# A change to a kernel

A Trainium2 kernel in Tile for eight cores. Each change is traced through the code before it is run; then its result is given, and at the end why.

## The inputs

From the reference program:

~~~python
kernel_name = 'mk_macaron_d1_jaxref_r4_05bff1'
~~~

The reference program's inputs, by name, type and shape, before any split over the cores:

~~~text
L0_attn_x: bfloat16 [2, 2048, 256]
L0_attn_Wp: bfloat16 [256, 40]
L0_attn_bp: bfloat16 [40]
L0_attn_Wv: bfloat16 [256, 256]
L0_attn_Wo: bfloat16 [256, 256]
L0_ffn_attn_nw: bfloat16 [256]
L0_ffn_attn_nb: bfloat16 [256]
L0_ffn_wg: bfloat16 [256, 8]
L0_ffn_inter_w: bfloat16 [8, 256, 1024]
L0_ffn_inter_b: bfloat16 [8, 1024]
L0_ffn_output_w: bfloat16 [8, 1024, 256]
L0_ffn_output_b: bfloat16 [8, 256]
L0_ffn_res_inter_w: bfloat16 [256, 1024]
L0_ffn_res_inter_b: bfloat16 [1024]
L0_ffn_res_output_w: bfloat16 [1024, 256]
L0_ffn_res_output_b: bfloat16 [256]
L0_ffn_res_coef: bfloat16 [256, 2]
~~~

## The kernel

This version passes the check below. Parts that the changes do not touch are left out, as marked.

~~~python
import concourse.bass as bass
import concourse.tile as tile
from concourse import mybir
from concourse.replica_groups import get_cc_xor_peer_info
F32 = mybir.dt.float32
F16 = mybir.dt.float16
BF16 = mybir.dt.bfloat16
I32 = mybir.dt.int32
U32 = mybir.dt.uint32
ALU = mybir.AluOpType
ACT = mybir.ActivationFunctionType
AX = mybir.AxisListType
GROUPS = [list(range(8))]
CORES = ("core_a", "core_b", "hbm")
def input_shard_spec():
    return {
        "L0_attn_x": (None, CORES, None),
        "L0_ffn_inter_w": (CORES, None, None),
        "L0_ffn_inter_b": (CORES, None),
        "L0_ffn_output_w": (CORES, None, None),
        "L0_ffn_output_b": (CORES, None),
    }
class Kernel:
    def __init__(self, tc, ins, outs):
        self.tc, self.nc, self.ins, self.out = tc, tc.nc, ins, outs[0]
    def constants(self, cp):
# ... lines 27 to 30 left out
        self.xbf = cp.tile([128, 4, 256], BF16, name="xbf")
        self.wgc = cp.tile([128, 2, 10], BF16, name="wgc_bf")
        self.colb = cp.tile([128, 20], BF16, name="colb")
        def column(lo, n, name, eng):
            src = ins[name][:] if len(ins[name].shape) == 1 else ins[name][0, :]
            eng.dma_start(out=self.colb[:, lo:lo + n], in_=src.rearrange("(k p) -> p k", p=128))
        nc.sync.dma_start(out=self.xbf[:, 0:2, :], in_=xv[0])
# ... lines 38 to 43 left out
        def load(name, shape, src, late=False):
            t = cp.tile(shape, BF16, name=name)
            if late:
                late_loads.append((t, src))
            else:
                nc.sync.dma_start(out=t[:], in_=src)
            return t
        def load_late(lo, hi):
            for t, src in late_loads[lo:hi]:
                first = t[0:1, 0:1] if len(t.shape) == 2 else t[0:1, 0, 0:1]
                nc.gpsimd.memset(first, 0.0)
                nc.sync.dma_start(out=t[:], in_=src)
        self.load_late = load_late
        column(12, 8, "L0_ffn_res_inter_b", nc.sync)
        self.rw1 = load("rw1", [128, 2, 1024], ins["L0_ffn_res_inter_w"].rearrange("(k p) n -> p k n", p=128))
        column(4, 8, "L0_ffn_inter_b", nc.sync)
        self.ew1 = load("ew1", [128, 2, 1024], ins["L0_ffn_inter_w"].rearrange("o (k p) n -> p (o k) n", p=128), late=True)
        self.ew2 = load("ew2", [128, 8, 256], ins["L0_ffn_output_w"].rearrange("o (k p) n -> p (o k) n", p=128), late=True)
        self.eb2 = load("eb2", [128, 256], ins["L0_ffn_output_b"][0, :].partition_broadcast(128), late=True)
        self.wv = load("wv", [128, 2, 256], ins["L0_attn_Wv"].rearrange("(k p) n -> p k n", p=128), late=True)
        self.wp = load("wp", [128, 2, 40], ins["L0_attn_Wp"].rearrange("(k p) n -> p k n", p=128), late=True)
        self.bp = load("bp", [128, 40], ins["L0_attn_bp"][:].partition_broadcast(128), late=True)
        self.rw2 = load("rw2", [128, 8, 256], ins["L0_ffn_res_output_w"].rearrange("(k p) n -> p k n", p=128), late=True)
        self.rb2 = load("rb2", [128, 256], ins["L0_ffn_res_output_b"][:].partition_broadcast(128), late=True)
        self.wo = load("wo", [128, 2, 256], ins["L0_attn_Wo"].rearrange("(k p) n -> p k n", p=128), late=True)
        ones = cp.tile([128, 128], F32, name="ones")
        nc.gpsimd.memset(ones[:], 1.0)
        def tile(name, shape, dt=F32, fill=None):
            t = cp.tile(shape, dt, name=name)
            if fill is not None:
                nc.gpsimd.memset(t[:], fill)
            return t
        def select(name, dt, op):
            t = tile(name, [128, 128], dt)
            nc.gpsimd.affine_select(out=t[:], in_=ones[:], compare_op=op, fill=0.0, base=0, pattern=[[1, 128]], channel_multiplier=-1)
            return t
        def ramp(ap, step, n, base=0, mult=0):
            nc.gpsimd.iota(ap, pattern=[[step, n]], base=base, channel_multiplier=mult, allow_small_or_imprecise_dtypes=True)
        self.fill = cp.tile([128, 512], BF16, name="fill")
        nc.vector.memset(self.fill[:], 0.5)
        self.idb = select("idb", BF16, ALU.is_equal)
        self.half = tile("half", [128, 4], fill=-0.5)
        self.epsr = tile("epsr", [128, 2], fill=1e-5)
        nc.gpsimd.memset(self.epsr[:, 1:2], 1e-17)
        self.onesb = tile("onesb", [1, 128], BF16, fill=1.0)
        self.ones256b = tile("ones256b", [128, 128], BF16, fill=1.0 / 256.0)
        onesh = tile("onesh", [128, 128], F16, fill=1.0)
        self.rev8 = tile("rev8", [128, 8])
        ramp(self.rev8[:], -1, 8, base=8)
        self.id16 = select("id16", F16, ALU.is_equal)
        self.zero = tile("zero", [32, 128], fill=0.0)
        self.io16 = tile("io16", [32, 512], F16)
        self.g1 = tile("g1", [64, 512], F16)
        self.g3 = tile("g3", [32, 512], F16)
        self.row = tile("row", [64, 130], F16)
        self.nrow = tile("nrow", [32, 130], F16)
        self.cols = tile("cols", [128, 20])
# ... lines 101 to 115 left out
        def setup_gate(ps):
            def step0():
                nc.gpsimd.tensor_copy(bcol[:], self.colb[:, 2:4].unsqueeze(2).to_broadcast([128, 2, 128]))
            def step1():
                nc.vector.tensor_tensor(out=gw[:], in0=self.wgc[:], in1=self.colb[:, 0:2].unsqueeze(2).to_broadcast([128, 2, 10]), op=ALU.mult)
            def step2():
                nc.vector.tensor_copy(self.g0h[:], gw[:])
            def step3():
                nc.vector.tensor_tensor(out=self.g0l[:], in0=gw[:], in1=self.g0h[:], op=ALU.subtract)
            def step4():
                self.pm = ps.tile([128, 2, 10], F32, name="pm", tag="po", bufs=2)
                for t, g in enumerate((self.g0h, self.g0l)):
                    for k in range(2):
                        nc.tensor.matmul(self.pm[:, 0, :], lhsT=onesh[:], rhs=g[:, k, :], start=t == 0 and k == 0, stop=t == 1 and k == 1)
                for k in range(2):
                    nc.tensor.matmul(self.pm[:, 1, :], lhsT=bcol[:, k, :], rhs=self.wgc[:, k, :], start=k == 0, stop=k == 1)
            def step5():
                nc.vector.tensor_copy(self.cols[:, 0:4], self.colb[:, 0:4])
                nc.vector.tensor_copy(self.csum[:], self.pm[:, 0, :])
                nc.vector.tensor_copy(self.bw[:], self.pm[:, 1, :])
            return step0, step1, step2, step3, step4, step5
        def centre_gate():
            nc.vector.scalar_tensor_tensor(out=gc[:], in0=self.csum[:].unsqueeze(1).to_broadcast([128, 2, 10]), scalar=-1.0 / 256.0, in1=gw[:],
                                           op0=ALU.mult, op1=ALU.add)
            nc.vector.tensor_copy(self.gh[:], gc[:])
            nc.vector.tensor_tensor(out=self.gl[:], in0=gc[:], in1=self.gh[:], op=ALU.subtract)
        self.centre_gate = centre_gate
        self.setup_gate = setup_gate
        def constants_route():
            self.id32 = select("id32", F32, ALU.is_equal)
            ramp(self.io16[:], 1, 512)
            ramp(self.g1[32:33, :], 1, 512)
        self.constants_route = constants_route
        def constants_late():
            self.upper = select("upper", F32, ALU.is_gt)
            self.upperi = select("upperi", F32, ALU.is_ge)
            nc.gpsimd.memset(self.row[32:33, :], 0.0)
            nc.gpsimd.memset(self.row[32:33, 128:129], 1.0)
            ramp(self.row[0:32, 129:130], 0, 1, mult=128)
            ramp(self.nrow[:, 129:130], 0, 1, mult=-128)
            ramp(io32[:], 1, 32)
            ramp(jcol[:], 0, 1, mult=1)
            self.ones16 = tile("ones16", [128, 1], F16, fill=1.0)
            self.upper16 = select("upper16", F16, ALU.is_gt)
        self.constants_late = constants_late
        def constants_attention():
            self.causal = select("causal", F16, ALU.is_ge)
            for d in range(5):
                nc.gpsimd.memset(wf[:, :, (1 << d):(2 << d)], sum(2.0 ** -k for k in range(d + 1, 6)) / 5.0)
            nc.gpsimd.memset(wf[:, :, 0:1], 0.0)
            for b in range(2):
                nc.gpsimd.memset(self.snd[b][:, :, :, 32:33], 1.0)
            nc.gpsimd.memset(self.kf[:, :, 0:1], 1.0)
            nc.gpsimd.memset(self.kt[:], 0.0)
            nc.gpsimd.memset(self.qt[:], 0.0)
        self.constants_attention = constants_attention
        def setup_routing():
            nc.vector.tensor_copy(self.cols[:, 4:20], self.colb[:, 4:20])
            nc.vector.tensor_copy(self.myrev[:], self.rev8[:, bass.ds(pid, 1)])
        self.setup_routing = setup_routing
        def setup_blocks():
            mp4 = tile("mp4", [32, 4])
            for b in range(2):
                nc.vector.tensor_scalar(out=mp4[:, 2 * b:2 * b + 2], in0=io32[:, bass.ds(pid * 2 + 16 * b, 2)], scalar1=jcol[:], scalar2=None, op0=ALU.is_gt)
            nc.vector.tensor_copy(self.mpre[:], mp4[:].unsqueeze(2).to_broadcast([32, 4, 128]))
        self.setup_blocks = setup_blocks
        def setup_wcol(ps):
            pw = ps.tile([128, 128], F16, name="pw", tag="sm")
            nc.tensor.transpose(pw[:], wf[:].rearrange("p a f -> p (a f)"), self.id16[:])
            nc.vector.tensor_copy(self.wcol[:], pw[:, 0:1])
        self.setup_wcol = setup_wcol
    def stat_tiles(self, sp):
        self.st = sp.tile([128, 4, 6], F32, name="st")
        self.mv = sp.tile([128, 4, 2], F32, name="mv")
        self.sq = sp.tile([128, 2, 4], F32, name="sq")
        self.rs = sp.tile([128, 2, 4], F32, name="rs")
        self.nms = sp.tile([128, 4], F32, name="nms")
        self.dum = sp.tile([128, 2], F32, name="dum")
    def bn(self, xt, i):
        self.nc.vector.bn_stats(out=self.st[:, i, :], in_=xt[:, i, :])
    def ag(self, i):
        self.nc.vector.bn_aggr(out=self.mv[:, i, :], in_=self.st[:, i, :])
    def eps(self, lo, hi, e):
        nc = self.nc
        nc.vector.tensor_scalar(out=self.sq[:, e, lo:hi], in0=self.mv[:, lo:hi, 1], scalar1=self.epsr[:, e:e + 1], scalar2=None, op0=ALU.add)
    def pow(self, lo, hi, e):
        self.nc.gpsimd.tensor_tensor(out=self.rs[:, e, lo:hi], in0=self.sq[:, e, lo:hi], in1=self.half[:, lo:hi], op=ALU.pow)
    def neg_mean(self, lo, hi, e):
        self.nc.vector.scalar_tensor_tensor(out=self.nms[:, lo:hi], in0=self.mv[:, lo:hi, 0], scalar=-1.0, in1=self.rs[:, e, lo:hi],
                                            op0=ALU.mult, op1=ALU.mult)
    def spin(self, n, cols=512):
        spun = self.pool.tile([128, 512], F32, name="spun", tag="ph", bufs=3)
        for _ in range(n):
            self.nc.tensor.matmul(spun[:, 0:cols], lhsT=self.fill[:, 0:128], rhs=self.fill[:, 0:cols], start=True, stop=True)
    def load_table(self, func):
        self.nc.scalar.activation(out=self.dum[:, 1:2], in_=self.dum[:, 0:1], func=func)
    def normed(self, z16, xt, i, e):
        self.nc.scalar.activation(out=z16[:, i, :], in_=xt[:, i, :], func=ACT.Identity, scale=self.rs[:, e, i:i + 1], bias=self.nms[:, i:i + 1])
    def send_z(self, cc, n, z16, i):
        zv = self.zall[n][:, :].rearrange("(b r i p) c -> b i p r c", b=2, r=8, p=128)
        return cc.remote_dma_broadcast_einops(zv[i // 2, i % 2], z16[:, i, :], remote_sem=self.sems[3 * n], repeat="R p c -> S p R c", exact_deps=True)
    def route(self, sp, cc, n, lg, lo, hi):
        nc = self.nc
        if lo == 0:
            self.lgs = sp.tile([128, 4, 10], F32, name="lgs")
            self.mx = sp.tile([128, 4, 2], F32, name="mx")
            self.oh = sp.tile([128, 4, 8], F32, name="oh")
            self.vme = sp.tile([128, 4], F32, name="vme")
# ... lines 224 to 227 left out
        if n == 0:
            nc.vector.tensor_tensor(out=lgs, in0=lg[:], in1=rs_all, op=ALU.mult)
        else:
            nc.vector.tensor_tensor(out=lgs, in0=lg[:], in1=self.lx[:, t, :], op=ALU.add)
            nc.vector.tensor_tensor(out=lgs, in0=lgs, in1=rs_all, op=ALU.mult)
        shift = self.gt[:] if n == 0 else self.bw[:].unsqueeze(1).to_broadcast([128, T, 10])
        nc.vector.tensor_tensor(out=lgs, in0=lgs, in1=shift, op=ALU.add)
        nc.vector.tensor_reduce(out=self.mx[:, t, 0], in_=lgs[:, :, 0:8], axis=AX.X, op=ALU.max)
# ... lines 236 to 241 left out
    def front(self, sp, pp, cc, xt):
        nc = self.nc
        z16 = sp.tile([128, 4, 256], F16, name="z16")
        xp = pp.tile([128, 2, 512], BF16, name="xp", tag="tr", bufs=2)
# ... lines 246 to 248 left out
        xs = sp.tile([128, 2, 512], BF16, name="xs")
        def half(h):
            nc.scalar.activation(out=xs[:, :, h * 256:(h + 1) * 256], in_=xp[:, :, h * 256:(h + 1) * 256], func=ACT.Copy)
        gate = self.setup_gate(pp)
        bn, ag = self.bn, self.ag
        eps, nm, pw = lambda lo, hi: self.eps(lo, hi, 1), lambda lo, hi: self.neg_mean(lo, hi, 1), lambda lo, hi: self.pow(lo, hi, 1)
        bn(xt, 0)
        ag(0)
# ... lines 257 to 280 left out
        lg = pp.tile([128, 4, 10], F32, name="lg", tag="sm")
# ... lines 282 to 291 left out
        self.gt = sp.tile([128, 4, 10], F32, name="gt")
# ... lines 293 to 297 left out
    def ffn(self, sp, pp, cc, n, xt, z16, lg, finish):
# ... lines 299 to 301 left out
        mv, rs, nms, cols = self.mv, self.rs, self.nms, self.cols
        self.route(sp, cc, n, lg, 0 if n == 0 else 2, 4)
        lgs, mx, vme = self.lgs, self.mx, self.vme
        rev = self.rev8[:].unsqueeze(1).to_broadcast([128, 4, 8])
# ... lines 306 to 312 left out
        zt = [pp.tile([128, 512], F16, name="zt", tag="tr", bufs=2) for _ in range(2)]
        for i in range(4):
            for k in range(2):
                nc.tensor.transpose(zt[k][:, i * 128:(i + 1) * 128], z16[:, i, k * 128:(k + 1) * 128], self.id16[:])
            if n == 1 and i < 3:
                self.spin(1)
        at16 = sp.tile([128, 2, 512], F16, name="at16")
        def affine(dst, src, k, eng):
            if eng is nc.scalar:
                nc.scalar.activation(out=dst, in_=src, func=ACT.Identity, scale=cols[:, k:k + 1], bias=cols[:, 2 + k:3 + k])
            else:
                nc.vector.tensor_scalar(out=dst, in0=src, scalar1=cols[:, k:k + 1], scalar2=cols[:, 2 + k:3 + k], op0=ALU.mult, op1=ALU.add)
        self.spin(3 if n == 0 else 4)
        affine(at16[:, 0, :], zt[0][:], 0, nc.scalar)
        affine(at16[:, 1, :], zt[1][:], 1, nc.vector)
# ... lines 328 to 331 left out
        hr = sp.tile([128, 8, 512], F16, name="hid")
        def res1(m):
            ph = pp.tile([128, 512], F32, name="ph", bufs=3)
            for k in range(2):
                nc.tensor.matmul(ph[:], lhsT=self.rw1[:, k, m * 128:(m + 1) * 128], rhs=at16[:, k, :], start=k == 0, stop=k == 1)
            nc.scalar.activation(out=hr[:, m, :], in_=ph[:], func=ACT.Gelu_apprx_tanh, bias=cols[:, 12 + m:13 + m])
        pos = []
        def res2(h):
            pos.append(pp.tile([128, 2, 256], F32, name="pr", tag="tr", bufs=2))
            for u in range(2):
                for k in range(8):
                    i = 2 * h + u
                    nc.tensor.matmul(pos[h][:, u, :], lhsT=hr[:, k, i * 128:(i + 1) * 128], rhs=self.rw2[:, k, :], start=k == 0, stop=k == 7)
        vflat = vall[:].rearrange("p b r i -> p (b r i)")
        vt = pp.tile([32, 128], F32, name="vt", tag="sm")
        nc.tensor.transpose(vt[:], vflat, self.id32[:])
        mt = sp.tile([32, 128], F32, name="mt")
        nc.vector.tensor_scalar(out=mt[:], in0=vt[:], scalar1=self.myrev[0:32, :], scalar2=None, op0=ALU.is_equal)
        cum = sp.tile([32, 128], F32, name="cum")
# ... lines 351 to 354 left out
        pb = pp.tile([32, 2], F32, name="pb", tag="sm")
        nc.tensor.matmul(pb[:, 0:1], lhsT=self.upper[0:32, 0:32], rhs=cum[:, 127:128], start=True, stop=True)
        nc.tensor.matmul(pb[:, 1:2], lhsT=self.upperi[0:32, 0:32], rhs=cum[:, 127:128], start=True, stop=True)
        res1(1)
        row, nrow, g1, g3 = self.row, self.nrow, self.g1, self.g3
        nc.gpsimd.tensor_scalar(out=nrow[:, 0:128], in0=cum[:], scalar1=-1.0, scalar2=0.0, op0=ALU.mult, op1=ALU.add)
        nc.vector.tensor_copy(row[0:32, 0:128], cum[:])
        nc.vector.tensor_scalar(out=g1[0:32, :], in0=self.io16[:], scalar1=pb[:, 0:1], scalar2=None, op0=ALU.is_ge)
        nc.vector.tensor_scalar(out=row[0:32, 128:129], in0=pb[:, 0:1], scalar1=-1.0, scalar2=None, op0=ALU.mult)
        nc.vector.tensor_copy(nrow[:, 128:129], pb[:, 0:1])
        nc.vector.tensor_scalar(out=g3[:], in0=self.io16[:], scalar1=pb[:, 1:2], scalar2=None, op0=ALU.is_ge)
        ct = sp.tile([128, 4], F32, name="ct")
        tok = sp.tile([128, 4], U32, name="tok")
        junk = sp.tile([128, 128], F16, name="junk")
        xe = sp.tile([128, 4, 256], F16, name="xe")
        sels = []
        for c in range(4):
            sel = pp.tile([128, 130], F32, name="sel", tag="tr" if c < 2 else "po", bufs=2)
            nc.tensor.matmul(sel[:], lhsT=g1[0:33, c * 128:(c + 1) * 128], rhs=row[0:33, :], start=True, stop=False)
            nc.tensor.matmul(sel[:], lhsT=g3[:, c * 128:(c + 1) * 128], rhs=nrow[:], start=False, stop=True)
            sels.append(sel)
            if c == 1:
# ... lines 377 to 382 left out
        for c in range(4):
            nc.gpsimd.indirect_dma_start(out=xe[:, c, :], out_offset=None, in_=zall[:, :],
                                         in_offset=bass.IndirectOffsetOnAxis(ap=tok[:, c:c + 1], axis=0))
        if n == 0:
            self.load_late(3, 99)
        oha = sp.tile([128, 8, 32], F16, name="oha")
        nc.vector.tensor_tensor(out=oha[:], in0=vflat.unsqueeze(1).to_broadcast([128, 8, 32]),
                                in1=self.rev8[:].unsqueeze(2).to_broadcast([128, 8, 32]), op=ALU.is_equal)
        oho = sp.tile([128, 4, 8], F16, name="oho")
# ... lines 392 to 400 left out
        pc = pp.tile([32, 8], F32, name="pc", tag="sm")
        for e in range(8):
            nc.tensor.matmul(pc[:, e:e + 1], lhsT=oha[:, e, :], rhs=self.ones16[:], start=True, stop=True)
        cnt = sp.tile([32, 8], F16, name="cnt")
        nc.vector.tensor_copy(cnt[:], pc[:])
# ... lines 406 to 408 left out
        ae = sp.tile([128, 2, 512], F16, name="ae")
        he = sp.tile([128, 8, 512], F16, name="hide")
        ye = sp.tile([128, 4, 256], F16, name="ye")
        def load_part(h):
            t0, T = parts[h]
            for k in range(2):
                xt_ = pp.tile([128, 256], F16, name="xet", tag="tr", bufs=2)
                for u in range(T):
                    nc.tensor.transpose(xt_[:, u * 128:(u + 1) * 128], xe[:, t0 + u, k * 128:(k + 1) * 128], self.id16[:])
                affine(ae[:, k, t0 * 128:(t0 + T) * 128], xt_[:, 0:T * 128], k, nc.scalar if k == 0 and h == 0 else nc.vector)
        def first(h, m):
            t0, T = parts[h]
            t = slice(t0 * 128, (t0 + T) * 128)
            ph = pp.tile([128, 256], F32, name="pf", tag="ph", bufs=3)
            for k in range(2):
                nc.tensor.matmul(ph[:, 0:T * 128], lhsT=self.ew1[:, k, m * 128:(m + 1) * 128], rhs=ae[:, k, t], start=k == 0, stop=k == 1)
            nc.scalar.activation(out=he[:, m, t], in_=ph[:, 0:T * 128], func=ACT.Gelu_apprx_tanh, bias=cols[:, 4 + m:5 + m])
        yv = yall[:, :].rearrange("(r i p) c -> i p r c", i=4, p=128)
        inc_y = 0
        def send_y(h):
            t0, T = parts[h]
            inc = 0
            for u in range(T):
                c = t0 + u
                nc.vector.tensor_tensor(out=ye[:, c, :], in0=pse[h][:, u, :], in1=self.eb2[:], op=ALU.add)
                inc += cc.remote_dma_broadcast_einops(yv[c], ye[:, c, :], remote_sem=s_y, repeat="R p c -> S p R c", exact_deps=True)
            return inc
        pse = {}
        def seconds(h, k):
            t0, T = parts[h]
            if k == 0:
                pse[h] = pp.tile([128, 2, 256], F32, name="po", bufs=2)
            for u in range(T):
                c = t0 + u
                nc.tensor.matmul(pse[h][:, u, :], lhsT=he[:, k, c * 128:(c + 1) * 128], rhs=self.ew2[:, k, :],
                                 start=k == 0 and u == 0, stop=k == 7, skip_group_check=True)
        pl = pp.tile([128, 4, 8], F32, name="pl", tag="sm")
        def places(lo, hi):
            for i in range(lo, hi):
                nc.tensor.matmul(pl[:, i, :], lhsT=self.upper16[:], rhs=oho[:, i, :], start=True, stop=False)
                nc.tensor.matmul(pl[:, i, :], lhsT=self.mpre[:, i, :], rhs=cnt[:], start=False, stop=True)
        load_part(0)
        places(0, 2)
# ... lines 452 to 454 left out
        lsel = sp.tile([128, 4, 8], F32, name="lsel")
        nc.vector.tensor_tensor(out=lsel[:], in0=pl[:], in1=oho[:], op=ALU.mult)
        loc = sp.tile([128, 4], F32, name="loc")
        nc.vector.tensor_reduce(out=loc[:], in_=lsel[:], axis=AX.X, op=ALU.add)
        sl = sp.tile([128, 4], F32, name="sl")
        nc.vector.tensor_scalar(out=sl[:], in0=vme[:], scalar1=-512.0, scalar2=4096.0, op0=ALU.mult, op1=ALU.add)
        slot = sp.tile([128, 4], U32, name="slot")
        nc.vector.scalar_tensor_tensor(out=slot[:], in0=loc[:], scalar=511.0, in1=sl[:], op0=ALU.min, op1=ALU.add)
        nc.vector.tensor_reduce(out=mx[:, :, 1], in_=lgs[:, :, 8:10], axis=AX.X, op=ALU.max)
        es = sp.tile([128, 4, 10], F32, name="es")
        nc.vector.tensor_tensor(out=es[:, :, 0:8], in0=lgs[:, :, 0:8], in1=mx8, op=ALU.subtract)
        nc.vector.tensor_tensor(out=es[:, :, 8:10], in0=lgs[:, :, 8:10], in1=mx[:, :, 1:2].to_broadcast([128, 4, 2]), op=ALU.subtract)
        bsc = sp.tile([128, 4, 2], F32, name="bsc")
        nc.vector.tensor_scalar(out=bsc[:, :, 0], in0=rs[:, 0, :], scalar1=0.5, scalar2=1.0, op0=ALU.mult, op1=ALU.add)
        nc.vector.scalar_tensor_tensor(out=bsc[:, :, 1], in0=mv[:, :, 0], scalar=-0.5, in1=rs[:, 0, :], op0=ALU.mult, op1=ALU.mult)
        base = sp.tile([128, 4, 256], F32, name="base")
        for i in range(4):
            nc.gpsimd.tensor_scalar(out=base[:, i, :], in0=xt[:, i, :], scalar1=bsc[:, i, 0:1], scalar2=bsc[:, i, 1:2], op0=ALU.mult, op1=ALU.add)
        for m in range(2, 27):
            if m in (5, 12):
                load_part(1 if m == 5 else 2)
            if m < 24:
                first(m // 8, m % 8)
# ... lines 478 to 483 left out
        sm = sp.tile([128, 4, 2], F32, name="sms")
# ... lines 485 to 487 left out
        hc0 = sp.tile([128, 4], F32, name="hc0")
        wm = sp.tile([128, 4], F32, name="wm")
# ... lines 490 to 505 left out
        me = sp.tile([128, 4, 256], F16, name="me")
        def mine(i):
            nc.gpsimd.indirect_dma_start(out=me[:, i, :], out_offset=None, in_=yall[:, :],
                                         in_offset=bass.IndirectOffsetOnAxis(ap=slot[:, i:i + 1], axis=0))
        for i in range(4):
# ... lines 511 to 515 left out
    def setup_lead(self, sp, pp):
        nc = self.nc
        pm = pp.tile([128, 512], F32, name="pm2", tag="ph", bufs=3)
        self.wvc = sp.tile([128, 2, 256], F16, name="wvc")
        self.wpc = sp.tile([128, 2, 40], F16, name="wpc")
        for w, o, wc, n in ((self.wp, 256, self.wpc, 40), (self.wv, 0, self.wvc, 256)):
            for k in range(2):
                nc.tensor.matmul(pm[:, o:o + n], lhsT=self.ones256b[:], rhs=w[:, k, :], start=k == 0, stop=k == 1)
        pms = sp.tile([128, 296], F32, name="pms")
        nc.scalar.activation(out=pms[:], in_=pm[:, 0:296], func=ACT.Copy)
        for w, o, wc, n in ((self.wp, 256, self.wpc, 40), (self.wv, 0, self.wvc, 256)):
            nc.gpsimd.tensor_tensor(out=wc[:], in0=w[:], in1=pms[:, o:o + n].unsqueeze(1).to_broadcast([128, 2, n]), op=ALU.subtract)
    def lead_turn(self, sp, pp, i):
        nc = self.nc
        ht = pp.tile([128, 2, 128], F16, name="ht", tag="tr", bufs=2)
        for k in range(2):
            nc.tensor.transpose(ht[:, k, :], self.h16[:, i, k * 128:(k + 1) * 128], self.id16[:])
        hts = sp.tile([128, 2, 128], F16, name="hts", bufs=4)
        nc.scalar.activation(out=hts[:], in_=ht[:], func=ACT.Copy)
        return hts
    def lead_product(self, pp, hts, apart=False):
        nc = self.nc
        pv = pp.tile([128, 512], F32, name="pv", tag="ph", bufs=3)
        pa = pp.tile([128, 40], F32, name="pa", tag="sm")[:] if apart else pv[:, 256:296]
        for k in range(2):
            nc.tensor.matmul(pa, lhsT=hts[:, k, :], rhs=self.wpc[:, k, :], start=k == 0, stop=k == 1)
        for k in range(2):
            nc.tensor.matmul(pv[:, 0:256], lhsT=hts[:, k, :], rhs=self.wvc[:, k, :], start=k == 0, stop=k == 1)
        return pv, pa
    def lead_values(self, pv, i, eng):
        nc, rs = self.nc, self.rs[:, 0, i:i + 1]
        out, src = self.snd[i // 2][:, :, i % 2, 0:32], pv[0][:, 0:256].rearrange("p (h d) -> p h d", h=8)
        if eng is nc.scalar:
            nc.scalar.activation(out=out, in_=src, func=ACT.Copy, scale=rs)
        else:
            nc.vector.tensor_scalar(out=out, in0=src, scalar1=rs, scalar2=None, op0=ALU.mult)
    def lead_paths(self, sp, pv, i):
        nc = self.nc
        lin = sp.tile([128, 40], F32, name="lin", bufs=2)
        nc.vector.scalar_tensor_tensor(out=lin[:], in0=pv[1], scalar=self.rs[:, 0, i:i + 1], in1=self.bp[:], op0=ALU.mult, op1=ALU.add)
        nc.scalar.activation(out=self.snd[i // 2][:, :, i % 2, 33:38], in_=lin[:].rearrange("p (h d) -> p h d", h=8), func=ACT.Tanh, scale=0.5)
    def exchange_heads(self, cc, b):
        part = self.rcv[:, 16 * b:16 * b + 16, :]
        s = self.sems[(6, 12)[b]]
        inc = cc.remote_dma_broadcast_einops(part.rearrange("p (r i) f -> p r (i f)", r=8), self.snd[b][:].rearrange("p s i f -> p s (i f)"),
                                             remote_sem=s, rearrange="R P S F -> S P R F")
        cc.wait_inc(s, inc, acquire=[part])
    def exchange_back(self, cc, b):
        s = self.sems[(7, 13)[b]]
        inc = cc.remote_dma_broadcast_einops(self.cr[b][:].rearrange("p r i d -> p r (i d)"),
                                             self.cs[:, 16 * b:16 * b + 16, :].rearrange("p (s i) d -> p s (i d)", s=8),
                                             remote_sem=s, rearrange="R P S F -> S P R F")
        cc.wait_inc(s, inc, acquire=[self.cr[b][:]])
    def turned_heads(self, sp, i, name):
        cta = sp.tile([128, 2, 4, 32], F16, name=name, bufs=2)
        self.nc.vector.tensor_copy(cta[:], self.cr[i // 2][:, :, i % 2, :].rearrange("p (k r) d -> p k r d", k=2))
        return cta
    def attend(self, sp, pp, ppool, cc):
        nc, kf, kt, qt, rcv, cs = self.nc, self.kf, self.kt, self.qt, self.rcv, self.cs
        offs = [0, 512, 1024, 896]
        def features(eng, lo, n):
            t = slice(lo, lo + n)
            for d in range(5):
                w = 1 << d
                eng.tensor_tensor(out=kf[:, t, w:2 * w], in0=kf[:, t, 0:w],
                                  in1=rcv[:, t, 33 + d:34 + d].to_broadcast([128, n, w]), op=ALU.mult)
        def flip(t0, n, pk):
            for x in range(n):
                nc.tensor.transpose(pk[0:32, x, :], kf[:, t0 + x, :], self.id16[:])
        def take(t0, n, pk, x=0):
            nc.vector.tensor_copy(qt[0:32, t0:t0 + n, :], pk[0:32, x:x + n, :])
        def keys(t0, n, eng):
            eng.tensor_scalar(out=kt[0:32, t0:t0 + n, :], in0=qt[0:32, t0:t0 + n, :], scalar1=self.wcol[0:32, :], scalar2=0.0, op0=ALU.mult, op1=ALU.add)
        def bounded(step):
            if step == 0:
                self.okc = sp.tile([128, 2], F32, name="okc")
                nc.vector.tensor_reduce(out=self.okc[:, 0:1], in_=rcv[:, :, 33:38], axis=AX.XY, op=ALU.max, apply_absolute_value=True)
                self.okh = sp.tile([128, 1], F16, name="okh")
                nc.vector.tensor_scalar(out=self.okh[:], in0=self.okc[:, 0:1], scalar1=1.0, scalar2=None, op0=ALU.is_le)
            elif step == 1:
                t = pp.tile([1, 1], F32, name="tp")
                nc.tensor.matmul(t[:], lhsT=self.okh[:], rhs=self.ones16[:], start=True, stop=True)
                self.okn = sp.tile([1, 1], I32, name="okn")
                nc.vector.tensor_copy(self.okn[:], t[:])
            else:
                self.bounded = nc.values_load(self.okn[:], engines=self.branching, min_val=0, max_val=128)
        chunks = []
        for nb, (b, Q) in enumerate(self.order):
            chunks += [(nb, "a"), (nb, "b")] + [(nb, c) for c in range(0, 4 * Q, 2)]
        state, psum = {}, {}
        avs = pp.tile([128, 2, 4, 64], F32, name="av", bufs=1)
        def score(n):
            nb, c = chunks[n]
            b, Q = self.order[nb]
            q0 = 16 * b + 4 * Q
            qall = qt[:, q0:q0 + 4, :].rearrange("f j t -> f (j t)")
            def mm(dst, j, lo):
                nc.tensor.matmul(dst, lhsT=kt[:, j, :], rhs=qall[:, lo:512], start=True, stop=True)
            s = psum[n] = pp.tile([128, 2, 512], F32, name="s", bufs=3)
            if c == "a":
                mm(s[:, 0, :], q0, 0)
                mm(s[:, 1, 0:384], q0 + 1, 128)
                mm(s[:, 1, 384:512], q0 + 3, 384)
            elif c == "b":
                mm(s[:, 0, 0:256], q0 + 2, 256)
            else:
                for u in range(2):
                    mm(s[:, u, :], 16 * b + c + u, 0)
        def exponent(n):
            nb, c = chunks[n]
            if nb not in state:
                state[nb] = (ppool.tile([128, 12, 512], F16, name="full"), ppool.tile([128, 1280], F16, name="diag"))
            full, diag = state[nb]
            s = psum.pop(n)
            if c == "a":
                nc.scalar.activation(out=diag[:, 0:1024], in_=s[:].rearrange("p a q -> p (a q)"), func=ACT.Exp)
                for t in (0, 1, 3):
                    nc.vector.tensor_tensor(out=diag[:, offs[t]:offs[t] + 128], in0=diag[:, offs[t]:offs[t] + 128], in1=self.causal[:], op=ALU.mult)
            elif c == "b":
                nc.scalar.activation(out=diag[:, 1024:1280], in_=s[:, 0, 0:256], func=ACT.Exp)
                nc.vector.tensor_tensor(out=diag[:, 1024:1152], in0=diag[:, 1024:1152], in1=self.causal[:], op=ALU.mult)
            else:
                nc.scalar.activation(out=full[:, c:c + 2, :], in_=s[:], func=ACT.Exp)
        def values(n):
# ... lines 640 to 645 left out
            if c == "a" or c == "b":
                for t in ((0, 1, 3) if c == "a" else (2,)):
                    for i in range(t, 4):
                        o = offs[t] + (i - t) * 128
                        todo.append((i, diag[:, o:o + 128], 4 * Q + t))
            else:
                todo = [(i, full[:, c + u, i * 128:(i + 1) * 128], c + u) for u in range(2) for i in range(4)]
            av = avs[:, nb % 2]
            for x, (i, lhs, jj) in enumerate(todo):
                nc.tensor.matmul(av[:, i, 0:33], lhsT=lhs, rhs=rcv[:, 16 * b + jj, 0:33], start=first and x == 0,
                                 stop=final and x == len(todo) - 1, skip_group_check=True)
            if final:
                q0 = 16 * b + 4 * Q
                rc = ppool.tile([128, 4, 1], F32, name="rc")
                nc.vector.reciprocal(rc[:], av[:, :, 32:33])
                nc.vector.tensor_tensor(out=cs[:, q0:q0 + 4, :], in0=av[:, :, 0:32], in1=rc[:].to_broadcast([128, 4, 32]), op=ALU.mult)
        def x_logits(step):
            if step < 4:
                part = (self.h16, self.l16)[step // 2]
                t = pp.tile([128, 2, 256], F16, name="tp")
                for u in range(2):
                    i = 2 * (step % 2) + u
                    for k in range(2):
                        nc.tensor.transpose(t[:, k, u * 128:(u + 1) * 128], part[:, i, k * 128:(k + 1) * 128], self.id16[:])
                if step % 2 == 0:
                    self.xs2[step // 2] = sp.tile([128, 2, 512], F16, name="xs2%d" % (step // 2))
                lo = 256 * (step % 2)
                nc.vector.tensor_copy(self.xs2[step // 2][:, :, lo:lo + 256], t[:])
            elif step < 6:
                t = pp.tile([128, 2, 10], F32, name="tp")
                terms = [(self.xs2[0], self.gh), (self.xs2[0], self.gl), (self.xs2[1], self.gh)]
                for u in range(2):
                    i = 2 * (step - 4) + u
                    for m, (x, g) in enumerate(terms):
                        for k in range(2):
                            nc.tensor.matmul(t[:, u, :], lhsT=x[:, k, i * 128:(i + 1) * 128], rhs=g[:, k, :],
                                             start=m == 0 and k == 0, stop=m == 2 and k == 1)
                nc.vector.tensor_copy(self.lx[:, 2 * (step - 4):2 * (step - 4) + 2, :], t[:])
            elif step == 6:
                t = pp.tile([128, 2, 256], BF16, name="tp")
                for j in range(2):
                    for k in range(2):
                        nc.tensor.transpose(t[:, k, j * 128:(j + 1) * 128], self.wo[:, j, k * 128:(k + 1) * 128], self.idb[:])
                self.wot = sp.tile([128, 2, 256], BF16, name="wot")
                nc.vector.tensor_copy(self.wot[:], t[:])
            else:
                t = pp.tile([128, 2, 10], F32, name="tp")
                for j in range(2):
                    for m, g in enumerate((self.gh, self.gl)):
                        for k in range(2):
                            nc.tensor.matmul(t[:, j, :], lhsT=self.wot[:, k, j * 128:(j + 1) * 128], rhs=g[:, k, :],
                                             start=m == 0 and k == 0, stop=m == 1 and k == 1)
                nc.vector.tensor_copy(self.wgh[:], t[:])
                nc.vector.tensor_tensor(out=self.wgl[:], in0=t[:], in1=self.wgh[:], op=ALU.subtract)
        own = {}
        def merge_0(step):
            i = step % 2
            if step < 2:
                if step == 0:
                    self.z16 = sp.tile([128, 4, 256], F16, name="z16")
                cta = self.turned_heads(sp, i, "cta")
                t = pp.tile([128, 2, 128], F16, name="tp")
                for k in range(2):
                    nc.tensor.transpose(t[:, k, :], cta[:, k, :, :].rearrange("p r d -> p (r d)"), self.id16[:])
                own[i] = sp.tile([128, 2, 128], F16, name="cts", bufs=4)
                nc.vector.tensor_copy(own[i][:], t[:])
            elif step < 4:
                t = pp.tile([128, 256], F32, name="tp")
                for k, part in enumerate((self.h16, self.l16)):
                    nc.tensor.matmul(t[:], lhsT=self.id16[:], rhs=part[:, i, :], start=k == 0, stop=False)
                for k in range(2):
                    nc.tensor.matmul(t[:], lhsT=own[i][:, k, :], rhs=self.wo[:, k, :], start=False, stop=k == 1)
                nc.vector.tensor_copy(self.x2[:, i, :], t[:])
                self.bn(self.x2, i)
                self.ag(i)
                self.eps(i, i + 1, 1)
                self.pow(i, i + 1, 1)
            elif step < 6:
                self.neg_mean(i, i + 1, 1)
                nc.vector.tensor_scalar(out=self.z16[:, i, :], in0=self.x2[:, i, :], scalar1=self.rs[:, 1, i:i + 1], scalar2=self.nms[:, i:i + 1],
                                        op0=ALU.mult, op1=ALU.add)
                inc = self.send_z(cc, 1, self.z16, i)
                self.inc_z = inc if i == 0 else self.inc_z + inc
            elif step == 6:
                own["lg"] = pp.tile([128, 2, 10], F32, name="tp")
                for u in range(2):
                    self.gate_products(own["lg"][:, u, :], own[u])
            else:
                self.route(sp, cc, 1, own["lg"], 0, 2)
        features(nc.vector, 12, 4)
        features(nc.gpsimd, 0, 12)
        def flipped(t0, eng, tag="tp"):
            pk = pp.tile([128, 4, 128], F16, name="tp") if tag == "tp" else pp.tile([128, 4, 128], F16, name="pk", tag="s", bufs=3)
            flip(t0, 4, pk)
            take(t0, 4, pk)
            keys(t0, 4, eng)
        flipped(12, nc.vector)
        flipped(0, nc.vector, "s")
        score(0)
        score(1)
        steps = {0: lambda: flipped(4, nc.vector), 1: lambda: flipped(8, nc.vector)}
        features(nc.gpsimd, 16, 16)
        nc.gpsimd.tensor_tensor(out=self.l16[:], in0=self.x1[:], in1=self.h16[:], op=ALU.subtract)
        for x in range(4):
            steps[3 + x] = lambda x=x: flipped(16 + 4 * x, nc.gpsimd)
        for x in range(8):
            steps[(7, 12, 13, 14, 15, 16, 19, 24)[x]] = lambda x=x: x_logits(x)
        N = len(chunks)
        steps[8] = lambda: bounded(0)
        steps[10] = lambda: bounded(1)
        steps[18] = lambda: bounded(2)
        for x in range(8):
            steps[26 + x] = lambda x=x: merge_0(x)
        for n in range(N):
            exponent(n)
            if n + 2 < N:
                score(n + 2)
            if n in (0, 1):
                steps[n]()
            if n > 1:
                values(n - 2)
            if n > 1 and n in steps:
                steps[n]()
            if n > 1 and chunks[n - 2][0] == 3 and chunks[n - 1][0] == 4:
                with self.tc.If(self.bounded < 128):
                    self.attend_shifted(sp, pp, 0)
                self.exchange_back(cc, 0)
        values(N - 2)
        values(N - 1)
    def attend_shifted(self, sp, pp, b):
        nc, tc, kt, qt, rcv, cs = self.nc, self.tc, self.kt, self.qt, self.rcv, self.cs
        at = sp.tile([128, 2048], F32, name="at")
        nc.gpsimd.iota(at[:], pattern=[[1, 2048]], base=0, channel_multiplier=0, allow_small_or_imprecise_dtypes=True)
        last = sp.tile([128, 16], F32, name="last")
        nc.gpsimd.iota(last[:], pattern=[[128, 16]], base=0, channel_multiplier=1, allow_small_or_imprecise_dtypes=True)
        low = sp.tile([128, 2048], F32, name="low")
        top = sp.tile([128, 2], F32, name="top")
        row = sp.tile([128, 16, 128], F16, name="prow")
        turned = sp.tile([128, 16, 128], F16, name="pturn")
        with tc.For_i(0, 16) as j:
            nc.vector.tensor_scalar(out=low[:], in0=at[:], scalar1=last[:, bass.ds(j, 1)], scalar2=-3e38, op0=ALU.is_gt, op1=ALU.mult)
            for x in range(4):
                t = pp.tile([128, 512], F32, name="tp")
                nc.tensor.matmul(t[:], lhsT=qt[:, bass.ds(j + 16 * b, 1), :].rearrange("f o t -> f (o t)"),
                                 rhs=kt[:, 16 * b + 4 * x:16 * b + 4 * x + 4, :].rearrange("f o t -> f (o t)"), start=True, stop=True)
                part = low[:, x * 512:(x + 1) * 512]
                nc.vector.tensor_tensor(out=part, in0=t[:], in1=part, op=ALU.add)
            nc.vector.tensor_reduce(out=top[:, 0:1], in_=low[:], axis=AX.X, op=ALU.max)
            nc.vector.tensor_scalar(out=top[:, 1:2], in0=top[:, 0:1], scalar1=-1.0, scalar2=None, op0=ALU.mult)
            nc.scalar.activation(out=row[:].rearrange("p a k -> p (a k)"), in_=low[:], func=ACT.Exp, bias=top[:, 1:2])
            for g in range(2):
                t = pp.tile([128, 8, 128], F16, name="tp")
                for x in range(8):
                    nc.tensor.transpose(t[:, x, :], row[:, 8 * g + x, :], self.id16[:])
                nc.vector.tensor_copy(turned[:, 8 * g:8 * g + 8, :], t[:])
            av = pp.tile([128, 33], F32, name="tp")
            for x in range(16):
                nc.tensor.matmul(av[:], lhsT=turned[:, x, :], rhs=rcv[:, 16 * b + x, 0:33], start=x == 0, stop=x == 15)
            nc.vector.reciprocal(top[:, 1:2], av[:, 32:33])
            nc.vector.tensor_scalar(out=cs[:, bass.ds(j + 16 * b, 1), :].rearrange("p o f -> p (o f)"), in0=av[:, 0:32], scalar1=top[:, 1:2],
                                    scalar2=None, op0=ALU.mult)
    def gate_products(self, out, cts):
        for t, g in enumerate((self.wgh, self.wgl)):
            for k in range(2):
                self.nc.tensor.matmul(out, lhsT=cts[:, k, :], rhs=g[:, k, :], start=t == 0 and k == 0, stop=t == 1 and k == 1)
    def merge(self, sp, pp, cc, xo):
        nc, z16 = self.nc, self.z16
        self.exchange_back(cc, 1)
        lg = pp.tile([128, 2, 10], F32, name="lg", tag="sm")
        ctss, sums = {}, {}
        for i in (2, 3):
            sums[i] = pp.tile([128, 256], F32, name="pq", tag="po", bufs=2)
            for k, part in enumerate((self.h16, self.l16)):
                nc.tensor.matmul(sums[i][:], lhsT=self.id16[:], rhs=part[:, i, :], start=k == 0, stop=False)
        self.spin(4)
        ctas = {i: self.turned_heads(sp, i, "cta") for i in (2, 3)}
        for i in (2, 3):
            pt = pp.tile([128, 2, 128], F16, name="pt", tag="tr", bufs=2)
            for k in range(2):
                nc.tensor.transpose(pt[:, k, :], ctas[i][:, k, :, :].rearrange("p r d -> p (r d)"), self.id16[:])
            ctss[i] = sp.tile([128, 2, 128], F16, name="cts", bufs=4)
            if i == 2:
                nc.scalar.activation(out=ctss[i][:], in_=pt[:], func=ACT.Copy)
            else:
                nc.vector.tensor_copy(ctss[i][:], pt[:])
        for i in (2, 3):
            for k in range(2):
                nc.tensor.matmul(sums[i][:], lhsT=ctss[i][:, k, :], rhs=self.wo[:, k, :], start=False, stop=k == 1)
            nc.vector.bn_stats(out=self.st[:, i, :], in_=sums[i][:])
        for i in (2, 3):
            self.ag(i)
            self.gate_products(lg[:, i - 2, :], ctss[i])
        self.eps(2, 4, 1)
        self.pow(2, 4, 1)
        self.neg_mean(2, 4, 1)
        for i in (2, 3):
            nc.scalar.activation(out=z16[:, i, :], in_=sums[i][:], func=ACT.Identity, scale=self.rs[:, 1, i:i + 1], bias=self.nms[:, i:i + 1])
        def keep():
            for i in (2, 3):
                nc.vector.tensor_copy(xo[:, i, :], sums[i][:])
        self.spin(4)
        return z16, lg, keep
    def to_rank_0(self, cc, every, part):
        for arm in self.tc.SwitchCoreId([mybir.EngineType.Pool], n=128):
            r = arm.logical % 8
            for i in part:
                s = self.sems[8 + i]
                if r:
                    to = get_cc_xor_peer_info(arm.logical, r)
                    cc.remote_dma(every[:, r, i, :], every[:, 0, i, :], remote_sem=s, pid=to.peer_pid, routing_id=to.peer_routing_id,
                                  dma_engine_mask=to.peer_dma_mask)
                else:
                    inc = sum(get_cc_xor_peer_info(arm.logical ^ x, x).peer_dma_mask.bit_count() for x in range(1, 8))
                    cc.wait_inc(s, inc, acquire=[every[:, 1:8, i, :]])
    def run(self):
# ... lines 861 to 864 left out
        with tc.sbuf_pool(name="cp", bufs=1) as cp, tc.sbuf_pool(name="sp", bufs=1) as sp:
            self.zall = [nc.dram_tensor("zall%d" % n, [4096, 256], F16) for n in range(2)]
            self.yall = [nc.dram_tensor("yall%d" % n, [4096, 256], F16) for n in range(2)]
            self.vall = [cp.tile([128, 2, 8, 2], F32, name="vall%d" % n) for n in range(2)]
            self.snd = [cp.tile([128, 8, 2, 38], F16, name="snd%d" % b) for b in range(2)]
            self.rcv = cp.tile([128, 32, 38], F16, name="rcv")
            self.cs = cp.tile([128, 32, 32], F16, name="cs")
            self.cr = [cp.tile([128, 8, 2, 32], F16, name="cr%d" % b) for b in range(2)]
            self.kf = cp.tile([128, 32, 32], F16, name="kf")
            self.kt = cp.tile([128, 32, 128], F16, name="kt")
            self.qt = cp.tile([128, 32, 128], F16, name="qt")
            self.lx = cp.tile([128, 4, 10], F32, name="lx")
            self.wgh = cp.tile([128, 2, 10], F16, name="wgh")
            self.wgl = cp.tile([128, 2, 10], F16, name="wgl")
            self.xs2 = {}
            every = cp.tile([128, 8, 4, 256], BF16, name="every")
            x1 = self.x1 = cp.tile([128, 4, 256], F32, name="x1")
            x2 = self.x2 = cp.tile([128, 4, 256], F32, name="x2")
            self.h16 = cp.tile([128, 4, 256], F16, name="h16")
            self.l16 = cp.tile([128, 4, 256], F16, name="l16")
            shared = [a[:, :] for a in self.zall + self.yall] + [v[:] for v in self.vall]
            shared += [self.rcv[:], every[:]] + [c[:] for c in self.cr]
            with tc.collective(replica_groups=GROUPS, shared_outs=shared, sems=14) as cc:
                self.sems = cc.sems
                with tc.psum_pool(name="psf0", bufs=1, reuse_waits="tile") as pp, tc.manual_schedule(**order):
# ... lines 890 to 895 left out
                    def finish0(me, wm, base):
                        def total(i):
                            nc.vector.scalar_tensor_tensor(out=x1[:, i, :], in0=me[:, i, :], scalar=wm[:, i:i + 1], in1=base[:, i, :],
                                                           op0=ALU.mult, op1=ALU.add)
                        bn, ag = lambda i: self.bn(x1, i), self.ag
                        def root(lo, hi):
                            self.eps(lo, hi, 0)
                            self.pow(lo, hi, 0)
                        def half(i):
                            nc.scalar.activation(out=self.h16[:, i, :], in_=x1[:, i, :], func=ACT.Copy)
                        turn = lambda i: self.lead_turn(sp, pp, i)
                        product = lambda t: self.lead_product(pp, t)
                        values = lambda pv, i: self.lead_values(pv, i, nc.scalar)
                        paths = lambda pv, i: self.lead_paths(sp, pv, i)
                        total(0)
                        half(0)
# ... lines 912 to 934 left out
                        total(3)
                        nc.gpsimd.tensor_copy(self.h16[:, 3, :], x1[:, 3, :])
                        bn(3)
                        t3 = turn(3)
                        ag(3)
                        root(3, 4)
                        p3 = self.lead_product(pp, t3, True)
                        values(p2, 2)
                        paths(p2, 2)
# ... lines 944 to 947 left out
                with tc.psum_pool(name="psa", bufs=1, reuse_waits="tile") as pp, tc.sbuf_pool(name="pp", bufs=2) as ppool, tc.manual_schedule(**order):
                    self.branching = mybir.ALL_ENGINES
                    self.attend(sp, pp, ppool, cc)
                    with tc.If(self.bounded < 128):
                        self.attend_shifted(sp, pp, 1)
                    self.load_table(ACT.Gelu_apprx_tanh)
                with tc.psum_pool(name="psf1", bufs=1, reuse_waits="tile") as pp, tc.manual_schedule(**order):
# ... lines 955 to 957 left out
                    def finish1(me, wm, base):
                        for part in ((0, 1, 2, 3),):
                            for i in part:
                                nc.vector.scalar_tensor_tensor(out=every[:, 0, i, :], in0=me[:, i, :], scalar=wm[:, i:i + 1], in1=base[:, i, :],
                                                               op0=ALU.mult, op1=ALU.add)
                            self.to_rank_0(cc, every, part)
                        with tc.If(self.rank < 1):
                            for b in range(2):
                                nc.sync.dma_start(out=self.out[b, 0:256, :].rearrange("(i p) d -> p i d", p=128), in_=every[:, 0, 2 * b:2 * b + 2, :])
                                for i in range(2):
                                    nc.sync.dma_start(out=o[b, i][:, 1:8, :], in_=every[:, 1:8, 2 * b + i, :])
                    self.ffn(sp, pp, cc, 1, x2, z16, lg, finish1)
def kernel(tc, ins, outs):
    Kernel(tc, ins, outs).run()
~~~

## The check

Each version is built for the chip and then run in the instruction-level simulator with its race detector on. The run must end, and the outputs must be finite and agree with the reference within bounds. A version can fail by a data race, a semaphore race, a deadlock, NaN or inf, wrong values, a read of memory that it has not written, or a refusal by the build. The simulator fills memory that was never written with NaN and refuses most reads of bytes that still belong to an earlier tile. Tile gives a tile its slot at its first write; tiles of one tag take their slots in the order in which the code first writes them, while other ready work may be reordered; a deadlock over slots is found when the kernel is built.

## Change 1, to the kernel above

~~~diff
--- before.py
+++ after.py
@@ -747,9 +747,9 @@
         features(nc.gpsimd, 16, 16)
         nc.gpsimd.tensor_tensor(out=self.l16[:], in0=self.x1[:], in1=self.h16[:], op=ALU.subtract)
         for x in range(4):
-            steps[3 + x] = lambda x=x: flipped(16 + 4 * x, nc.gpsimd)
+            steps[(3, 5, 6, 7)[x]] = lambda x=x: flipped(16 + 4 * x, nc.gpsimd)
         for x in range(8):
-            steps[(7, 12, 13, 14, 15, 16, 19, 24)[x]] = lambda x=x: x_logits(x)
+            steps[(12, 13, 14, 15, 18, 19, 24, 25)[x]] = lambda x=x: x_logits(x)
         N = len(chunks)
         steps[8] = lambda: bounded(0)
         steps[10] = lambda: bounded(1)
@@ -760,6 +760,10 @@
             exponent(n)
             if n + 2 < N:
                 score(n + 2)
+            else:
+                spun = pp.tile([128, 256], F32, name="tp")
+                for _ in range(4):
+                    nc.tensor.matmul(spun[:], lhsT=self.fill[:, 0:128], rhs=self.fill[:, 0:256], start=True, stop=True)
             if n in (0, 1):
                 steps[n]()
             if n > 1:
@@ -784,20 +788,20 @@
         turned = sp.tile([128, 16, 128], F16, name="pturn")
         with tc.For_i(0, 16) as j:
             nc.vector.tensor_scalar(out=low[:], in0=at[:], scalar1=last[:, bass.ds(j, 1)], scalar2=-3e38, op0=ALU.is_gt, op1=ALU.mult)
-            for x in range(4):
-                t = pp.tile([128, 512], F32, name="tp")
+            for x in range(8):
+                t = pp.tile([128, 256], F32, name="tp")
                 nc.tensor.matmul(t[:], lhsT=qt[:, bass.ds(j + 16 * b, 1), :].rearrange("f o t -> f (o t)"),
-                                 rhs=kt[:, 16 * b + 4 * x:16 * b + 4 * x + 4, :].rearrange("f o t -> f (o t)"), start=True, stop=True)
-                part = low[:, x * 512:(x + 1) * 512]
+                                 rhs=kt[:, 16 * b + 2 * x:16 * b + 2 * x + 2, :].rearrange("f o t -> f (o t)"), start=True, stop=True)
+                part = low[:, x * 256:(x + 1) * 256]
                 nc.vector.tensor_tensor(out=part, in0=t[:], in1=part, op=ALU.add)
             nc.vector.tensor_reduce(out=top[:, 0:1], in_=low[:], axis=AX.X, op=ALU.max)
             nc.vector.tensor_scalar(out=top[:, 1:2], in0=top[:, 0:1], scalar1=-1.0, scalar2=None, op0=ALU.mult)
             nc.scalar.activation(out=row[:].rearrange("p a k -> p (a k)"), in_=low[:], func=ACT.Exp, bias=top[:, 1:2])
-            for g in range(2):
-                t = pp.tile([128, 8, 128], F16, name="tp")
-                for x in range(8):
-                    nc.tensor.transpose(t[:, x, :], row[:, 8 * g + x, :], self.id16[:])
-                nc.vector.tensor_copy(turned[:, 8 * g:8 * g + 8, :], t[:])
+            for g in range(4):
+                t = pp.tile([128, 4, 128], F16, name="tp")
+                for x in range(4):
+                    nc.tensor.transpose(t[:, x, :], row[:, 4 * g + x, :], self.id16[:])
+                nc.vector.tensor_copy(turned[:, 4 * g:4 * g + 4, :], t[:])
             av = pp.tile([128, 33], F32, name="tp")
             for x in range(16):
                 nc.tensor.matmul(av[:], lhsT=turned[:, x, :], rhs=rcv[:, 16 * b + x, 0:33], start=x == 0, stop=x == 15)
~~~

### Trace

1. The diff in order.
 - Hunk 1a: the four batch-1 `flipped(16 + 4 * x, nc.gpsimd)` calls move from keys 3, 4, 5, 6 of `steps` to 3, 5, 6, 7. They touch `kt`, `qt`, `kf` and tag "tp".
 - Hunk 1b: the eight `x_logits` calls move from keys 7, 12, 13, 14, 15, 16, 19, 24 to 12, 13, 14, 15, 18, 19, 24, 25. They touch `xs2`, `lx`, `wot`, `wgh`, `wgl` and tag "tp".
 - Hunk 2: where `n + 2 < N` is false, a [128, 256] F32 tile `spun` of tag "tp" gets four matmuls from `fill`.
 - Hunk 3a: the score loop of `attend_shifted` goes from four 512-column tiles to eight 256-column tiles of "tp".
 - Hunk 3b: its transpose loop goes from two groups of eight to four groups of four.

2. Chunk numbers first. Each entry of `self.order` gives `(nb, "a")`, `(nb, "b")` and then `range(0, 4 * Q, 2)`, that is 2 + 2Q chunks. The assignment of `self.order` is left out. The test `chunks[n - 2][0] == 3 and chunks[n - 1][0] == 4` is followed by `exchange_back(cc, 0)`, which suggests four blocks of batch 0 and then batch 1. With Q = 0 to 3 in each batch there would be 8 + 12 = 20 chunks per batch, so N = 40. The findings below do not rest on that exact figure.

3. Do the moved flips still come before their scores? `flipped(16)`, `flipped(20)`, `flipped(24)` and `flipped(28)` run at n = 3, 5, 6, 7. With 20 chunks in batch 0, the first batch-1 score is `score(20)`, traced at n = 18. The last writer of `kt` and `qt` for tiles 28 to 31 is traced at n = 7. `kf` for tiles 16 to 31 comes from `features(nc.gpsimd, 16, 16)`, traced before the loop, and Tile tracks that dependency. This closes under the inferred order. Key 7 also no longer collides with an `x_logits` key, since the new list begins at 12.

4. Do the new `x_logits` keys collide with another key? `steps` is a plain dictionary, so a later assignment replaces an earlier one. The keys in order of assignment are:
 - 0 and 1;
 - 3, 5, 6, 7 for the flips;
 - 12 → `x_logits(0)`, 13 → 1, 14 → 2, 15 → 3, 18 → 4, 19 → 5, 24 → 6, 25 → 7;
 - then `steps[8] = lambda: bounded(0)`, `steps[10] = lambda: bounded(1)`, `steps[18] = lambda: bounded(2)`;
 - then `steps[26 + x]` for x = 0 to 7, which is 26 to 33.
 
 Key 18 is assigned twice. `bounded(2)` comes after the `x_logits` loop, so it replaces `x_logits(4)`. At n = 18, `steps[n]()` runs only `bounded(2)`. The old list had 16 and 19 and left 18 free. `x_logits(4)` is therefore never called.

5. What did `x_logits(4)` write? It takes the branch `elif step < 6:` with `step - 4 = 0`, computes products for i = 0 and 1, and ends in `nc.vector.tensor_copy(self.lx[:, 2 * (step - 4):2 * (step - 4) + 2, :], t[:])`. For step 4 that is `lx[:, 0:2, :]`. Step 5 at n = 19 writes only `lx[:, 2:4, :]`. `lx` is made by `self.lx = cp.tile([128, 4, 10], F32, name="lx")`, with no fill. No other printed line writes it.

6. Who reads `lx[:, 0:2, :]`? `merge_0(7)` at n = 33 calls `self.route(sp, cc, 1, own["lg"], 0, 2)`. In `route` with n = 1 the line is `nc.vector.tensor_tensor(out=lgs, in0=lg[:], in1=self.lx[:, t, :], op=ALU.add)`. The definition of `t` is among the left-out lines, but the operand `lg` is `own["lg"]` of shape [128, 2, 10], and the call passes lo = 0 and hi = 2, so the slice has two blocks, 0 to 1. The later `route` in `ffn` with lo = 2 and hi = 4 reads the two that were written. So 20 F32 values per partition are read without a writer. The tile got its slot at the step 5 write, and `cp` is opened before every other printed SBUF pool, so these bytes are unlikely to hold an older tile. They hold the never-written fill, NaN. The read sits on every core's path and depends on no timing.

7. What follows from it? Were that read let through, `lgs` would become NaN for blocks 0 and 1. Multiplication by `rs_all` and the added shift would keep the NaN, and the maximum, the one-hot and the routing values would be formed from it. NaN downstream would thus be a consequence. The earlier event is the read itself, by the first add in `route`.

8. Are the remaining `x_logits` calls in order? Steps 0 to 3 at 12 to 15 fill both halves of `xs2[0]` and `xs2[1]`. Step 5 at 19 reads them. Step 6 at 24 writes `wot`, step 7 at 25 writes `wgh` and `wgl`, and `gate_products` first reads these in `merge_0(6)` at 32. That part closes.

9. Hunk 2. The condition fails for n = N - 2 and n = N - 1 only. `fill[:, 0:128]` and `fill[:, 0:256]` are BF16 SBUF written by `nc.vector.memset(self.fill[:], 0.5)`. The output is 256 F32 = 1 KiB, within one bank. Each matmul has start and stop set, so its bits start fresh; the Trainium skill says `first_mm` clears the output's whole 2 KiB bank on the quadrants written, and the only open tenant of that bank is `spun` itself. For N = 40 these are n = 38 and 39, and the last "tp" tile before them, `own["lg"]`, has its last read traced at 33. A single slot can be handed on, so no cycle appears.

10. PSUM space in pool "psa". "s" takes 4 KiB times 3 = 6 banks, "av" takes 2 × 4 × 64 × 4 = 2048 bytes = 1 bank, and "tp" takes 1 bank. The total is 8, and a smaller "tp" still pads to one bank.

11. Hunk 3a. For x = 0 the key slice is `16 * b` to `16 * b + 2`, 2 × 128 = 256 columns, into `low[:, 0:256]`. For x = 3 it is tiles 6 and 7 into 768:1024. For x = 7 it is tiles 14 and 15 into 1792:2048. All 2048 columns are covered once.

12. Hunk 3b. For g = 0 to 3 tiles 4g to 4g + 3 are turned, the last being 12 to 15. Each `t` is 4 × 128 × 2 = 1 KiB of F16 in PSUM, matching F16 `row`. `turned` is fully written before `av` reads it. This closes.

13. Weighing. Hunks 2 and 3 close. The lost `x_logits(4)` is certain on every schedule: the doubled key 18 leaves `lx[:, 0:2, :]` without a writer, and `route` reads it in `merge_0(7)`. The forecast is a failure at that read of never-written memory. A report worded as NaN is the nearest alternative, since the fill is NaN.

Verdict before the run: it reads memory that it has not written, or goes out of bounds (chance of passing: 3 in 100).

### Result

The version read memory that it had not written, or went out of bounds.

~~~text
concourse.bass_interp.WorkerFailure: Worker process crashed during simulation: 1 (exit code 1), 2 (exit code 1), 3 (exit code 1), 4 (exit code 1), 5 (exit code 1), 6 (exit code 1), 7 (exit code 1), 8 (exit code 1)
Worker 1 raised RuntimeError: Attempt to read data for sbuf tensor lx_111 (id: 17) accessed memory that's uninitialized
(The other workers' errors are in this exception's `raised`, and on stderr.)
~~~

## Trying a fix

Steps 4 to 6 of the trace found this fault: the message names `lx_111` as uninitialized, raised by worker 1. Key 18 falls to `bounded(2)`, so `x_logits(4)` needs a free key after 15 and before the read at 33; 16 is free.

~~~diff
--- before.py
+++ after.py
@@ -750,5 +750,5 @@
             steps[(3, 5, 6, 7)[x]] = lambda x=x: flipped(16 + 4 * x, nc.gpsimd)
         for x in range(8):
-            steps[(12, 13, 14, 15, 18, 19, 24, 25)[x]] = lambda x=x: x_logits(x)
+            steps[(12, 13, 14, 15, 16, 19, 24, 25)[x]] = lambda x=x: x_logits(x)
         N = len(chunks)
         steps[8] = lambda: bounded(0)
~~~

All step keys are now distinct, so `x_logits(4)` writes `lx[:, 0:2, :]` after steps 0 to 3 filled `xs2` and before `merge_0(7)` reads it. Key 16 already carried a product step in the passing version. One more "tp" tile is written and read in turn, and PSUM stays at 8 banks. The moved flips and the `spun` tiles could hide a second fault, since the first run stopped at the read of `lx`; both traced as closed, so the risk is small. Chance of passing: 92 in 100.

The patched version passed the check.

The patch cures the fault: `x_logits(4)` runs again and fills its half of `lx`. It adds no order beyond the moved step and gives up only key 18 for it; key 17, which `steps` leaves unused, would have served too. The pass covers the two other hunks together with the new keys, with neither tested alone, and the patched version was not run on a chip. For hunk 3 the pass shows little more than that it builds: `attend_shifted` is called only under `If(self.bounded < 128)`, and `bounded` counts the partitions whose values in `rcv[:, :, 33:38]` are at most 1.0 in size. Those values come from `ACT.Tanh`, so the count should be 128 and the branch should not be taken.

## Why change 1 failed

The deciding rule is Python's: where one key of a plain dictionary is assigned twice, the last assignment stands and the earlier function is dropped without an error. Before the change the keys of `steps` were distinct, and 18 belonged to `bounded(2)` alone; that is what protected these lines.

A chip would be harmed too (not run): the code would add whatever those bytes hold to the routing logits of two blocks. No fact of the chip enters the rule.

The trace in hindsight. The forecast was right. Step 4 decided it by listing the assignments in order, and steps 5 and 6 followed the lost write to its reader. One clause of step 3 is false in its wording: key 7 cannot "no longer" collide, since before the change it held only `x_logits(0)` and no key of `steps` occurred twice. The change gives key 7 to a flip and takes `x_logits(0)` off it, so the conclusion that key 7 is used once stands. Step 6 rested partly on the left-out definition of `t`, inferred from shape and bounds. The assignment of `self.order` is left out, so step 3 rested on the guess of 20 chunks in batch 0, and the chunk numbers 38 and 39 in step 9 on the guess that N is 40. The sentence in step 2 that the findings do not rest on that figure is therefore too wide: it holds for the fault, whose read at 33 needs only N above 33, but not for step 3. The first result settles the doubt in step 13 between a refused read and a NaN report: the read was refused. The patched version passed with the moved flips and hunk 2 in place, which agrees with the steps that found them closed; steps 11 and 12, on hunk 3, rest on the reading of the code, since the run should not enter that branch.

To carry over. When a change renumbers the keys of a dictionary of deferred steps, list every assignment to that dictionary in program order, check that no key occurs twice, and follow any lost step to the readers of what it wrote.
